# A change to a kernel

A Trainium2 kernel in raw Bass. Each change is traced through the code before it is run; then its result is given, and at the end why.

## The inputs

From the reference program:

~~~python
kernel_name = 'mk_vit_tower_d2_tok_img1024_r4_a0db8c'
~~~

The reference program's inputs, by name, type and shape:

~~~text
x: float32 [16, 3, 96, 96]
L0_tok_W_lin: float32 [256, 768]
L0_tok_b_lin: float32 [256]
L0_tok_class_token: float32 [1, 1, 256]
L0_tok_position_embeddings: float32 [1, 37, 256]
L0_attn_norm1_w: float32 [256]
L0_attn_norm2_w: float32 [256]
L0_attn_g_wq: float32 [256, 256]
L0_attn_g_kv_down: float32 [256, 64]
L0_attn_g_k_up: float32 [64, 64]
L0_attn_g_v_up: float32 [64, 64]
L0_attn_g_wo: float32 [256, 256]
L0_attn_l_wq: float32 [256, 256]
L0_attn_l_wk: float32 [256, 64]
L0_attn_l_wv: float32 [256, 64]
L0_attn_l_wo: float32 [256, 256]
L0_ffn_gate_w: float32 [32, 256]
L0_ffn_gate_bias: float32 [32]
L0_ffn_expert_gate: float32 [32, 128, 256]
L0_ffn_expert_up: float32 [32, 128, 256]
L0_ffn_expert_down: float32 [32, 256, 128]
L0_ffn_shared_gate: float32 [256, 256]
L0_ffn_shared_up: float32 [256, 256]
L0_ffn_shared_down: float32 [256, 256]
L1_attn_qkv_w: float32 [768, 256]
L1_attn_qkv_b: float32 [768]
L1_attn_out_w: float32 [256, 256]
L1_attn_out_b: float32 [256]
L1_ffn_w1: float32 [1024, 256]
L1_ffn_b1: float32 [1024]
L1_ffn_w2: float32 [256, 1024]
L1_ffn_b2: float32 [256]
~~~

## The kernel

This version passes the check below. Parts that the changes do not touch are left out, as marked.

~~~python
from contextlib import ExitStack
import concourse.bass as bass
from concourse import mybir
B = 16
PATCH, GRID = 16, 6
S = GRID * GRID + 1
T = B * S
D = 256
P = 128
C = D // P
KT = 3 * PATCH * PATCH // P
HEADS, KVH, HD = 16, 4, 16
# ... lines 13 to 16 left out
PAIRS = B // 2
# ... lines 18 to 21 left out
G4 = HEADS // KVH
# ... lines 23 to 70 left out
def program(nc, x, w_lin, consts, consts_bf, vecs, g_wq, g_down, g_k, g_v, g_wo, l_wq, l_wk, l_wv, l_wo,
# ... lines 72 to 74 left out
    with ExitStack() as ctx:
        def sb(name, shape, dt=f32):
            return ctx.enter_context(nc.sbuf_tensor(name, shape, dt))
        def sem(name):
            return ctx.enter_context(nc.semaphore(name))
# ... lines 80 to 93 left out
        OT = C * T
# ... lines 95 to 109 left out
        ars0 = sb("ars0", [P, T])
        var = sb("var", [P, T])
        nt = sb("nt", [P, T])
# ... lines 113 to 117 left out
        ot4 = region[:, 0:OT].rearrange("p (c t) -> p c t", c=C)
# ... lines 119 to 129 left out
        mx = sb("mx", [P, 2, HEADS])
        ot = sb("ot", [P, C, T])
        sig = sb("sig", [P, TT, EXPERTS])
        choice = sb("choice", [P, TT, EXPERTS])
        masked = sb("masked", [P, TT, EXPERTS])
        repl = sb("repl", [P, TT, EXPERTS])
        wts = sb("wts", [P, TT, EXPERTS])
        top = sb("top", [P, TT, GROUPS, 8])
        gsum = sb("gsum", [P, TT, GROUPS])
        grank = sb("grank", [P, TT, GROUPS])
        ahead = sb("ahead", [P, TT, GROUPS, 2 * GROUPS])
        wsum = sb("wsum", [P, TT])
        zeros = sb("zeros", [P, HALF], bf16)
        wtr = sb("wtr", [P, TT, EXPERTS])
        xh = sb("xh", [P, C, T], f32r)
        xl = sb("xl", [P, C, T], f32r)
        kt = [z[:] for z in (ars0, var)]
        dg = xl[:].rearrange("p c t -> p (c t)").rearrange("p (k h s) -> p k h s", k=2, h=HEADS)
        NRING = 4
        ring_all = km[:].rearrange("p c i t -> p (c i t)")
        ring = [ring_all[:, i * EW:(i + 1) * EW] for i in range(NRING)]
        split_all = sb("split_all", [P, 2 * NRING * EW], f32r)
        wh = [split_all[:, i * EW:(i + 1) * EW] for i in range(NRING)]
        wl = [split_all[:, (NRING + i) * EW:(NRING + i + 1) * EW] for i in range(NRING)]
        wb = sb("wb", [P, NRING, T])
        pairs_r = split_all[:, 0:P]
        PW = 2 * (T + D)
# ... lines 157 to 162 stand in the diff
                 [z[:].rearrange("p c t -> p (c t)") for z in (x0, sq)])]
        sg, gu, act = ra, rb, rt
        ah = sb("ah", [P, 2, HALF], f32r)
        al = sb("al", [P, 2, HALF], f32r)
        hidq = km[:].rearrange("p c i t -> p (c i t)").bitcast(bf16)[:, 0:FC * T].rearrange("p (c t) -> p c t", c=FC)
        xq = sq[:].rearrange("p c t -> p (c t)").bitcast(bf16)[:, 0:C * T].rearrange("p (c t) -> p c t", c=C)
        peak = sb("peak", [P, FC])
        pk = sb("pk", [P, 6])
        pk1 = sb("pk1", [P, 4])
        pkp = sb("pkp", [P, 2, PEAK_PARTS])
        scale = sb("scale", [P, 4])
        inv = sb("inv", [P, 4])
        sxw = sb("sxw", [P, 2])
        b1s = sb("b1s", [P, FC])
        eps = sb("eps", [P, 4])
        spare = sb("spare", [P, 16])
        rc = sb("rc", [P, G4 * S])
        omean = sb("omean", [P, C])
        outbc = sb("outbc", [P, C])
        outc_sb = w2_sb[:, 0:C * D].rearrange("p (c d) -> p c d", c=C)
        psum = ctx.enter_context(nc.psum_tensor("psum", [P, 8, 512], f32))
        ps = [psum[:, i, :] for i in range(8)]
        def const(name, rows=P):
            a, b = CONST_COLS[name]
            return cst[0:rows, a:b]
        def vector(name):
            a, b = VEC_COLS[name]
# ... lines 190 to 192 left out
        def half(hf):
            return slice(hf * HALF, (hf + 1) * HALF)
# ... lines 195 to 203 left out
        s_hx = sem("residuals_added")
# ... lines 205 to 220 left out
        s_var = sem("variance_summed")
        s_ars = sem("table_rsqrt_ready")
        s_xw = sem("tokens_weighted")
        s_xn = sem("normalised_ready")
        s_vread = sem("variance_ahead_of_the_experts_read")
        s_x0s = sem("attention_stream_normalised")
        s_x0 = sem("attention_stream_ready")
        s_lat = sem("latent_summed")
        s_latv = sem("latent_copied")
        s_proj = sem("qk_projected")
        s_qcp = sem("qk_copied")
        s_swap = sem("qk_rows_exchanged")
        s_rope = sem("rope_products_ready")
        s_rsum = sem("rope_summed")
        s_rscaled = sem("rope_scaled")
        s_qsq = sem("qk_squares_ready")
        s_qms = sem("qk_mean_square_summed")
        s_qars = sem("qk_table_rsqrt_ready")
        s_qars2 = sem("qk_table_rsqrt_squared")
        s_qk = sem("qk_ready")
        s_km = sem("key_variants_ready")
        s_kmv = sem("vector_key_variants_ready")
        s_vps = sem("values_projected")
        s_v = sem("values_copied")
        s_v0 = sem("first_values_of_an_attention_copied")
        s_s = sem("scores_summed")
# ... lines 247 to 252 stand in the diff
        s_wts = sem("weights_ready")
        s_wtr = sem("weights_transposed")
        s_wout = sem("weight_rows_stored")
        s_wb = [sem(f"weights_on_all_partitions{i}") for i in range(NRING)]
        s_xh = sem("token_high_parts_ready")
        s_xs = sem("tokens_split")
        s_wsh = sem("expert_high_parts_ready")
        s_wsl = sem("expert_low_parts_ready")
        s_g = sem("gate_summed")
        s_u = sem("up_summed")
        s_sg = sem("silu_ready")
        s_act = sem("weighted_activation_ready")
        s_ah = sem("activation_high_part_ready")
        s_alp = sem("shared_activation_low_part_ready")
        s_al = sem("activation_low_part_ready")
        s_down = sem("down_summed")
        s_outb = sem("output_bias_ready")
        s_wcen = sem("output_weights_centred")
        s_cb = sem("output_bias_in_the_centred_stream")
        s_wc = sem("centred_attention_projected")
        s_cp = sem("first_half_of_the_projection_copied")
        s_c0 = sem("first_half_of_the_centred_stream_ready")
        s_wu = sem("last_attention_projected")
        s_hn = sem("last_projection_copied")
        s_qkps = sem("last_qk_projected")
        s_qkev = sem("last_q_copied")
# ... lines 279 to 320 left out
        def _(sp):
# ... lines 322 to 325 left out
            sp.dma_start(nt[:, 0:NBF], consts_bf).then_inc(s_cst, 16)
# ... lines 327 to 342 left out
            sp.wait_ge(s_s, 2 * PAIRS)
# ... lines 344 to 350 left out
            def spread_weights(i, row):
                sp.dma_start(wb[:, i, :], row.broadcast_to([P, T])).then_inc(s_wb[i], 16)
# ... lines 353 to 380 left out
        def _(pool):
# ... lines 382 to 386 left out
            nc.gpsimd.memset(qt[:, :, T:TP], 0.0).then_inc(s_init, 1)
            nc.gpsimd.memset(e[:, :, EC:], 1.0).then_inc(s_init, 1)
            def norm_weighted(n, weight, factor):
                src = x0 if n == 1 else xc
                for hf in range(2):
                    if n == 1:
                        pool.wait_ge(s_x0, C * (hf + 1))
                    else:
                        pool.wait_ge(s_cent, chunk_count(n, hf, C - 1))
                    for c in range(C):
                        ins = nc.gpsimd.tensor_scalar(xn[:, c, half(hf)], src[:, c, half(hf)],
                                                      weight[:, c:c + 1], -0.5 * factor, ALU.mult, ALU.mult)
                    ins.then_inc(s_xw, 1)
            def rope_sums(a):
                for u in range(NPROJ):
                    n = a * NPROJ + u
                    pool.wait_ge(s_rope, n + 1)
                    if n >= 2:
                        pool.wait_ge(s_qk, n - 1)
                    nc.gpsimd.tensor_tensor(rt[:, u % 2, :], ra[:, u % 2, :], rb[:, u % 2, :], ALU.add)\
                        .then_inc(s_rsum, 1)
                    pool.wait_ge(s_rsum, n + 1)
                    pool.wait_ge(s_qars, n + 1)
                    nc.gpsimd.tensor_tensor(rt[:, u % 2, :], rt[:, u % 2, :], rs[:, u % 2, :], ALU.mult)\
                        .then_inc(s_rscaled, 1)
            own = [0]
            def link(ins):
# ... lines 414 to 440 stand in the diff
                    .then_inc(s_wsl, 1)
            def activation_low_part(n, j):
                pool.wait_ge(s_ah, n + 1)
                nc.gpsimd.tensor_tensor(al[:, j, :], act[:, j, :], ah[:, j, :].bitcast(f32), ALU.subtract)\
                    .then_inc(s_alp, 1)
            for i in range(3):
                low_part(i, i)
            activation_low_part(0, 0)
            low_part(3, 3)
            for n in range(1, 2 * SHARED):
                activation_low_part(n, n % 2)
            def quantise_piece(k):
                w, wq_ = ((w1_sb, w1q), (w2_sb, w2q))[k // WPIECES]
                cols = slice(k % WPIECES * WPIECE, (k % WPIECES + 1) * WPIECE)
                nc.gpsimd.tensor_scalar(w[:, cols], w[:, cols], inv[:, k // WPIECES:k // WPIECES + 1], ROUND,
                                        ALU.mult, ALU.add).then_inc(s_wqt, 1)
                pool.wait_ge(s_wqt, k + 1)
                nc.gpsimd.tensor_scalar(wq_[:].rearrange("p c n -> p (c n)")[:, cols], w[:, cols], 1.0, -ROUND,
                                        ALU.mult, ALU.add).then_inc(s_wq, 1)
            def clear_piece(k):
                cols = slice(k * VPIECE, (k + 1) * VPIECE)
                nc.gpsimd.memset(region[:, cols], 0.0).then_inc(s_vz, 1)
            for u in range(NRING, UNITS):
                low_part(u, u % NRING)
                k = u - NRING
                if k == 0:
                    pool.wait_ge(s_sc, 1)
# ... lines 468 to 470 left out
                elif k < 2 * WPIECES + VPIECES:
                    clear_piece(k - 2 * WPIECES)
            for p in range(PAIRS):
                pool.wait_ge(s_mx, p + 1)
                if p >= 2:
                    pool.wait_ge(s_s, 2 * PAIRS + p - 1)
# ... lines 477 to 486 left out
        def _(act_e):
# ... lines 488 to 496 left out
            for k in range(KT):
# ... lines 498 to 501 left out
                if k:
                    nc.scalar.activation(pw_hi[i], w_lin_sb[:, k, :], ACT.Copy).then_inc(s_pwh, 1)
                for hf in range(2) if k else (1,):
                    nc.scalar.activation(px_hi[i][:, half(hf)], patches[:, k, half(hf)], ACT.Copy).then_inc(s_pxh, 1)
# ... lines 506 to 512 left out
            def norm(n, eps_at=0):
# ... lines 514 to 519 left out
                for hf in range(2):
# ... lines 521 to 523 left out
                    nc.scalar.activation(nt[:, half(hf)], ars[:, half(hf)], ACT.Square).then_inc(s_ars, 1)
# ... lines 525 to 528 left out
            def stream_rsqrt(hf):
# ... lines 530 to 532 left out
                nc.scalar.activation(nt[:, half(hf)], ars[:, half(hf)], ACT.Square).then_inc(s_ars, 1)
            def layer_norm_scale(hf):
                act_e.wait_ge(s_xn, hf + 1)
                nc.scalar.activation(var[:, half(hf)], ps[2 + hf][:, 0:HALF], ACT.Identity, bias=eps[:, 0:1])
                nc.scalar.activation(ars0[:, half(hf)], ps[2 + hf][:, 0:HALF], ACT.Abs_reciprocal_sqrt,
                                     bias=eps[:, 0:1]).then_inc(s_ars, 1)
            def latent_copied(hf):
                act_e.wait_ge(s_lat, hf + 1)
                nc.scalar.activation(latent[:, half(hf)], ps[2 + hf][0:LAT, 0:HALF], ACT.Copy).then_inc(s_latv, 1)
            def key_variants(a, hf):
                act_e.wait_ge(s_qk, a * NPROJ + QK_UNITS.index((2, hf)) + 1)
                if a == 1:
                    act_e.wait_ge(s_s, PAIRS)
                for g in range(ACT_VARIANTS):
                    ins = nc.scalar.activation(km[:, 0, g, half(hf)], sq[:, 0, half(hf)], ACT.Copy,
                                               scale=const("onehot4")[:, g:g + 1])
                ins.then_inc(s_km, 1)
            def qk_units(a):
                for u in range(NPROJ + 1):
# ... lines 552 to 558 left out
                    if u < NPROJ:
# ... lines 560 to 562 left out
                        nc.scalar.activation(qcopy[:, u % 2, :], ps[PROJ_BANKS[u % 3]][:, 0:HALF], ACT.Copy)\
# ... lines 564 to 573 left out
                        act_e.wait_ge(s_qars, m + 1)
                        nc.scalar.activation(rs2[:, (u - 1) % 2, :], rs[:, (u - 1) % 2, :], ACT.Square)\
                            .then_inc(s_qars2, 1)
                    if u >= 2 and QK_UNITS[u - 2][0] == 2:
                        key_variants(a, QK_UNITS[u - 2][1])
            def last_query_variants(hf):
                for c in range(C):
                    for g in range(4):
                        ins = nc.scalar.activation(qvar[hf][c][:, g, :], qt[:, c, half(hf)], ACT.Copy,
                                                   scale=const("onehot4")[:, g:g + 1])
                ins.then_inc(s_qvar, 1)
            def second_values_copied(a):
                if a == 0:
                    act_e.wait_ge(s_vz, 1)
                act_e.wait_ge(s_vps, 2 * a + 2)
                for g in range(2):
                    rows = slice(64 * g, 64 * g + S)
                    ins = nc.scalar.activation(v4[rows, HB:B, :, g, :],
                                               ps[2][rows, :].rearrange("p (i h d) -> p i h d", i=HB, h=KVH),
                                               ACT.Copy)
                ins.then_inc(s_v, 1)
            def exponentials(a, p):
                n = a * PAIRS + p
                act_e.wait_ge(s_s, n + 1)
                if n >= 2:
                    act_e.wait_ge(s_o, n - 1)
                sb0 = score_bank(a, p)
# ... lines 601 to 611 stand in the diff
                    load_table(ACT.Abs_reciprocal_sqrt)
                    stream_squares(0)
                    stream_rsqrt(0)
                    stream_squares(1)
                qk_units(a)
                load_table(ACT.Exp)
                attention(a)
            def high_part(u, i, r, reused=True):
                act_e.wait_ge(s_ring[i], r * 16 + 16)
                if reused:
                    act_e.wait_ge(s_down, 2 * (u - NRING + 1))
                    act_e.wait_ge(s_wsl, u - NRING + 1)
                nc.scalar.activation(wh[i], ring[i], ACT.Copy).then_inc(s_wsh, 1)
            AHEAD = 2
            load_table(ACT.Abs_reciprocal_sqrt)
            for i in range(2):
                high_part(i, i, 0, False)
            norm(2)
            load_table(ACT.Sigmoid)
            for hf in range(2):
                act_e.wait_ge(s_xn, 4 + hf + 1)
                nc.scalar.activation(xh[:, :, half(hf)], xn[:, :, half(hf)], ACT.Copy, scale=-0.5).then_inc(s_xh, 1)
                if hf == 0:
                    high_part(2, 2, 0, False)
            act_e.wait_ge(s_log, 1)
            nc.scalar.activation(sig[:].rearrange("p t n -> p (t n)"), ps[6][:, 0:TT * EXPERTS], ACT.Sigmoid, scale=-0.5)\
                .then_inc(s_sig, 1)
            load_table(ACT.Silu)
            def expert_unit(n, j, gate, bank=4):
# ... lines 641 to 643 left out
                nc.scalar.activation(ah[:, j, :], act[:, j, :], ACT.Copy).then_inc(s_ah, 1)
# ... lines 645 to 647 left out
            def rounded(n):
                act_e.wait_ge(s_act, n + 1)
                nc.scalar.activation(ah[:, n % 2, :], act[:, n % 2, :], ACT.Copy).then_inc(s_ah, 1)
# ... lines 651 to 681 left out
            def experts_copied(hf):
                act_e.wait_ge(s_down, 2 * UNITS - 2 + 2 * hf)
                nc.scalar.activation(h[:, 0, half(hf)], ps[hf][:, 0:HALF], ACT.Copy).then_inc(s_h, 1)
# ... lines 685 to 688 left out
            def rsqrt_of_half(hf):
# ... lines 690 to 692 left out
                nc.scalar.activation(nt[:, half(hf)], ars[:, half(hf)], ACT.Square).then_inc(s_ars, 1)
# ... lines 694 to 711 left out
            def last_values_copied(b):
                act_e.wait_ge(s_vps, 4 + b + 1)
                for j in range(2):
                    rows = slice(64 * j, 64 * j + S)
                    ins = nc.scalar.activation(v16[rows, 4 * b:4 * b + 4, :, j, :],
                                               ps[VALUE_BANKS[b]][rows, :].rearrange("p (i h d) -> p i h d", i=4, h=HEADS // 2),
                                               ACT.Copy, scale=-0.5)
# ... lines 719 to 722 left out
            def last_rsqrt(hf):
# ... lines 724 to 726 left out
                nc.scalar.activation(nt[:, half(hf)], ars[:, half(hf)], ACT.Square).then_inc(s_ars, 1)
# ... lines 728 to 735 left out
            for p in range(PAIRS - 1):
# ... lines 737 to 742 left out
            nc.scalar.activation(rt[:], psum[:, 2:4, 0:HALF], ACT.Copy).then_inc(s_cp, 1)
            exponentials(2, PAIRS - 1)
# ... lines 745 to 755 left out
            nc.scalar.activation(xn[:, :, half(1)], xn[:, :, half(1)], ACT.Copy, bias=ROUND, scale=inv[:, 2:3])\
# ... lines 757 to 769 left out
            for ch in range(ACT_CHUNKS):
                nc.scalar.activation(hid[:, ch, :], hid[:, ch, :], ACT.Copy, bias=ROUND, scale=inv[:, 3:4])\
# ... lines 772 to 776 left out
        def _(dve):
# ... lines 778 to 790 left out
            def norm_apply(n, count, eps_at=0, halves=range(2)):
                for hf in halves:
                    dve.wait_ge(s_ars, count + hf + 1)
                    t, y = nt[:, half(hf)], ars[:, half(hf)]
# ... lines 795 to 813 left out
            def scales_of(k, n, bank, count, factor=1.0, parts=1):
# ... lines 815 to 820 left out
                return nc.vector.reciprocal(inv[:, k:k + n], scale[:, k:k + n])
# ... lines 822 to 837 left out
                        nc.vector.tensor_tensor(images(ra[:, u % 2, :]), images(ps[PROJ_BANKS[u % 3]][:, 0:HALF]), cos,
                                                ALU.mult).then_inc(s_rope, 1)
                    if u == NPROJ:
                        first_values_copied(a)
                    if u >= 1:
                        w, k = u - 1, (u - 1) % 2
                        dve.wait_ge(s_qars2, n)
                        t = ps[MEAN_BANKS[w]][:, 0:HALF]
                        link(nc.vector.scalar_tensor_tensor(t, t, eps[:, 2:3], rs2[:, k, :], ALU.add, ALU.mult))
                        dve.wait_ge(s_rscaled, n)
                        j, hf = QK_UNITS[w]
                        dst = qt[:, j, half(hf)] if j < 2 else sq[:, 0, half(hf)]
                        ins = nc.vector.scalar_tensor_tensor(dst, t, -3.0, rt[:, k, :], ALU.add, ALU.mult)
                        ins.then_inc(s_qk, 1)
                    if u in (QK_UNITS.index((2, 0)) + 2, NPROJ):
                        hf = u // NPROJ
                        for g in range(ACT_VARIANTS, 4):
                            ins = nc.vector.tensor_scalar(km[:, 0, g, half(hf)], sq[:, 0, half(hf)],
                                                          const("onehot4")[:, g:g + 1], None, ALU.mult)
                        ins.then_inc(s_kmv, 1)
            def first_values_copied(a):
                if a == 0:
                    dve.wait_ge(s_vz, 1)
                dve.wait_ge(s_vps, 2 * a + 1)
                for g in range(2):
                    rows = slice(64 * g, 64 * g + S)
# ... lines 864 to 875 stand in the diff
                                        rc[:].rearrange("p (b c s) -> p b c s", b=2, c=C), ALU.mult).then_inc(s_on, 1)
            def normalise_outputs(p):
# ... lines 878 to 884 stand in the diff
                                        rc[:].rearrange("p (b c s) -> p b c s", b=2, c=C), ALU.mult).then_inc(s_on, 1)
            def stream_added(hf):
                dve.wait_ge(s_wo, hf + 1)
                dve.wait_ge(s_x0s, hf + 1)
                for c in range(C):
                    nc.vector.tensor_tensor(x0[:, c, half(hf)], x0[:, c, half(hf)], ps[2 - 2 * hf + c][:, 0:HALF], ALU.add)\
                        .then_inc(s_x0, 1)
            nc.vector.memset(zeros[:], 0.0).then_inc(s_zero, 1)
            for k in range(KT):
                i = k % PATCH_SLOTS
                if k == 0:
                    dve.wait_ge(s_x[0], 32)
                    nc.vector.tensor_copy(pw_hi[0], w_lin_sb[:, 0, :]).then_inc(s_pfirst, 1)
                    nc.vector.tensor_copy(px_hi[0][:, half(0)], patches[:, 0, half(0)]).then_inc(s_pfirst, 1)
                    dve.wait_ge(s_pfirst, 1)
                else:
                    dve.wait_ge(s_pwh, k)
                nc.vector.tensor_tensor(pw_lo[i], w_lin_sb[:, k, :], pw_hi[i].bitcast(f32), ALU.subtract).then_inc(s_pwl, 1)
                for hf in range(2):
                    if k == 0 and hf == 0:
                        dve.wait_ge(s_pfirst, 2)
                    else:
                        dve.wait_ge(s_pxh, 2 * k + hf)
                    nc.vector.tensor_tensor(px_lo[i][:, half(hf)], patches[:, k, half(hf)],
                                            px_hi[i][:, half(hf)].bitcast(f32), ALU.subtract).then_inc(s_pxl, 1)
            dve.wait_ge(s_cst, 48)
            nc.vector.tensor_copy(cstb[:], nt[:, 0:NBF]).then_inc(s_init, 1)
            link(nc.vector.tensor_tensor(posb[:].rearrange("p c s -> p (c s)"), vector("pos"), vector("base"),
                                         ALU.add))
            for hf in range(2):
                dve.wait_ge(s_tok, hf + 1)
                for c in range(C):
                    ins = nc.vector.tensor_tensor(
                        h[:, c, half(hf)].rearrange("p (b s) -> p b s", s=S),
                        ps[2 * c + hf][:, 0:HALF].rearrange("p (b s) -> p b s", s=S),
                        bc(posb[:, c, :].unsqueeze(1), [P, HB, S]), ALU.add)
                ins.then_inc(s_h, 1)
            centre(0)
            norm_apply(0, 0, 1)
            for a in range(2):
# ... lines 925 to 933 stand in the diff
                    weight_peak(0, 0)
                    weight_peak(0, 1)
                    norm_apply(1, 4, 2, (0,))
                    dve.wait_ge(s_obias, 2)
                    nc.vector.tensor_tensor(outbc[:], outb[:], bc(ps[7][:, 4:5], [P, C]), ALU.subtract).then_inc(s_outb, 1)
                    stream_added(1)
                    weight_peak(0, 2)
# ... lines 941 to 948 stand in the diff
                    for m in range(C):
                        y = h[:, m, half(hf)]
                        ins = nc.vector.tensor_tensor(y, y, ps[4 + 2 * m + hf][:, 0:HALF], ALU.add)
                    ins.then_inc(s_h, 1)
                    if hf == 0:
                        weight_peak(1, 1)
                        weight_peak(1, 2)
            centre(2)
            weight_peak(1, 3)
            weight_peaks()
            norm_apply(2, 6)
            for hf in range(2):
                dve.wait_ge(s_xh, hf + 1)
                nc.vector.scalar_tensor_tensor(xl[:, :, half(hf)], xn[:, :, half(hf)], -0.5,
                                               xh[:, :, half(hf)].bitcast(f32), ALU.mult, ALU.subtract).then_inc(s_xs, 1)
            dve.wait_ge(s_pkb, 1)
            nc.vector.tensor_reduce(pk1[:, 0:2], ps[7][:, 0:2 * P].rearrange("p (n c) -> p n c", n=2), AX.X, ALU.max)\
                .then_inc(s_pkr, 1)
            def shared_product(n, j):
                dve.wait_ge(s_sg, n + 1)
                dve.wait_ge(s_u, n + 1)
                nc.vector.tensor_tensor(act[:, j, :], sg[:, j, :], ps[5 + 2 * j][:, 0:HALF], ALU.mult).then_inc(s_act, 1)
            dve.wait_ge(s_sig, 1)
            bias = bc(vector("gate_bias").unsqueeze(1), [P, TT, EXPERTS])
            link(nc.vector.tensor_tensor(choice[:], sig[:], bias, ALU.add))
            for t in range(TT):
                for g in range(GROUPS):
# ... lines 976 to 1010 left out
            link(nc.vector.reciprocal(wsum[:], wsum[:]))
# ... lines 1012 to 1018 left out
            nc.vector.reciprocal(inv[:, 0:2], scale[:, 0:2]).then_inc(s_sc, 1)
# ... lines 1020 to 1047 left out
            for j in range(2):
                nc.vector.tensor_tensor(act[:, j, :], ps[4 + 2 * j][:, 0:HALF], wb[:, 2, half(j)], ALU.mult).then_inc(s_act, 1)
# ... lines 1050 to 1055 left out
            nc.vector.tensor_tensor(act[:, 0, :], ps[5][:, 0:HALF], wb[:, 3, half(0)], ALU.mult).then_inc(s_act, 1)
            dve.wait_ge(s_sg, 8)
            nc.vector.tensor_tensor(gu[:, 1, :], ps[7][:, 0:HALF], wb[:, 3, half(1)], ALU.mult).then_inc(s_mulc, 1)
# ... lines 1059 to 1065 left out
            with dve.Fori(1, UNITS // NRING) as r:
                for i in range(NRING):
                    dve.wait_ge(s_wb[i], r * 16 + (16 if i >= SHARED else 0))
                    for j in range(2):
                        expert_unit(r * (2 * NRING) + (2 * i + j), j, ps[6 + j][:, 0:HALF], wb[:, i, half(j)])
            for u in range(UNITS - 2, UNITS):
                dve.wait_ge(s_wb[u % NRING], u // NRING * 16)
            def row_of(n):
                u, hf = LAST_UNITS[n]
                return wb[:, u % NRING, half(hf)]
# ... lines 1076 to 1120 left out
            for p in range(PAIRS + 2):
                if p < PAIRS:
# ... lines 1123 to 1133 left out
            for hf in range(2):
                dve.wait_ge(s_ars, 10 + hf + 1)
                t, y = nt[:, half(hf)], ars[:, half(hf)]
# ... lines 1137 to 1182 left out
        def _(pe):
# ... lines 1184 to 1256 left out
            def row_scores(p):
                pe.wait_ge(s_kvar, p // (PAIRS // 2) + 1)
# ... lines 1259 to 1270 left out
            def scores(a, p):
                n = a * PAIRS + p
# ... lines 1273 to 1282 left out
                else:
                    pe.wait_ge(s_dg, p + 1)
                    pe.wait_ge(s_qvar, p // (PAIRS // 2) + 1)
                    if p >= 1:
                        pe.wait_ge(s_e, n)
                    for gp in range(2):
                        mm(ps[b0 + gp][0:ROWS, 0:HALFPOS * S], pairs_r[:, 0:ROWS],
                           dg[:, p % 2, gp * HALFPOS:(gp + 1) * HALFPOS, :].rearrange("p h s -> p (h s)"),
                           True, False)
                if a == 2:
                    hf = p // (PAIRS // 2)
                    for b in range(2):
                        for c in range(C):
                            cols = slice((2 * b + c) * 2 * S, (2 * b + c + 1) * 2 * S)
                            for r in range(2):
                                rows = slice(64 * r, 64 * r + 64)
                                for g in range(2):
                                    ins = mm(ps[b0 + r][64 * g:64 * g + S, cols].rearrange("p (v s) -> p v s", v=2),
                                             kt[c][rows, image(2 * p + b)],
                                             qvar[hf][c][rows, g:4:2, image(2 * p + b - hf * HB)], False, True)
                    ins.then_inc(s_s, 1)
                    return
                for b in range(2):
                    for kl in range(2):
                        at = (2 * b + kl) * C * S
                        for kp in range(2):
                            for gp in range(2):
                                cols, rows = image(2 * p + b), slice(64 * kp, 64 * kp + 64)
                                ins = mm(ps[b0 + kp][64 * gp:64 * gp + S, at:at + C * S].rearrange("p (c s) -> p c s", c=C),
                                         km[rows, 0, 2 * gp + kl, cols], qt[rows, :, cols], False, True)
                ins.then_inc(s_s, 1)
            def grouped_values(a, p):
# ... lines 1315 to 1321 stand in the diff
                        mm(ps[1 - p % 2][VP * kv:VP * (kv + 1), b * C * S:(b + 1) * C * S],
                           v4[0:ROWS, 2 * p + b, kv, :, :].rearrange("p g d -> p (g d)"),
                           ex[:, kv // 2, b, kv % 2, :], True, True)
                for kv in range(KVH):
                    ins = mm(ps[1 - p % 2][VP * kv:VP * (kv + 1), G4 * S:2 * G4 * S].rearrange("p (b n) -> p b n", b=2),
                             const("pair_ones", ROWS), ex[:, kv // 2, :, kv % 2, :], True, True)
                ins.then_inc(s_o, 1)
# ... lines 1329 to 1335 stand in the diff
                        for j in range(4):
                            mm(ps[p % 2][VP * j:VP * (j + 1), (2 * b + c) * S:(2 * b + c + 1) * S],
                               v16[0:ROWS, 2 * p + b, 4 * c + j, :, :].rearrange("p g d -> p (g d)"),
                               ex[:, j // 2, b, c, j % 2, :], True, True)
                for j in range(4):
                    ins = mm(ps[p % 2][VP * j:VP * (j + 1), G4 * S:2 * G4 * S].rearrange("p (b c n) -> p b c n", b=2, c=C),
                             const("pair_ones", ROWS), ex[:, j // 2, :, :, j % 2, :], True, True)
# ... lines 1343 to 1349 stand in the diff
                        ins = mm(ps[bank][:, 0:HALF], wo_sb[:, c, m * P:(m + 1) * P],
                                 ot4[:, c, half(hf)], c == 0, c == C - 1)
                ins.then_inc(s_wo, 1)
            def stream_variance(hf):
                for c in range(C):
                    pe.wait_ge(s_sq, C * hf + c + 1)
                    ins = mm(ps[2 + hf][:, 0:HALF], const("mean"), sq[:, c, half(hf)], c == 0, c == C - 1)
                ins.then_inc(s_var, 1)
            def centred_projection(m):
                for c in range(C):
                    ins = mm(ps[2 + m][:, 0:HALF], outc_sb[:, c, m * P:(m + 1) * P], ot[:, c, half(0)], c == 0, c == C - 1)
                if m == C - 1:
                    ins.then_inc(s_wc, 1)
            def seed_projection(m):
                mm(ps[4 + m][:, 0:HALF], const("ident"), xc[:, m, half(1)], True, False)
            def add_projection(m, quarter):
                for c in range(C):
                    ins = mm(ps[4 + m][:, quarter * QUARTER:(quarter + 1) * QUARTER], outc_sb[:, c, m * P:(m + 1) * P],
                             ot[:, c, HALF + quarter * QUARTER:HALF + (quarter + 1) * QUARTER], False, c == C - 1)
                if quarter == 1:
                    ins.then_inc(s_wc, 1)
            def plain_projection(hf):
                for m in range(C):
                    for c in range(C):
                        ins = mm(ps[2 * hf + m][:, 0:HALF], outw_sb[:, c, m * P:(m + 1) * P], ot[:, c, half(hf)],
                                 c == 0, c == C - 1)
                ins.then_inc(s_wu, 1)
# ... lines 1377 to 1391 left out
            def attention(a):
                for p in range(PAIRS + 1):
                    if p == 1:
                        pe.wait_ge(s_rope, NPROJ * (a + 1))
                    if p == PAIRS // 2:
                        half_ready(a, 1)
                    if p < PAIRS:
                        scores(a, p)
                    if p >= 1:
# ... lines 1401 to 1408 left out
                        if p == 1 + PAIRS // 2:
                            pe.wait_ge(s_v, a + 1)
                        if p == PAIRS and a == 0:
                            project_grouped(0, 0)
                        grouped_values(a, p - 1)
            def last_value_sums(b, images=range(4)):
                if b >= 2:
                    pe.wait_ge(s_v, 2 + b - 1)
                for i in images:
                    at = (4 * b + i) * S
                    for k in range(C):
                        for j in range(2):
                            wv = qkv_sb[:, k, 2 * D:3 * D].rearrange("p (h g d) -> p h g d", g=2, d=HD)[:, :, j, :]
                            ins = mm(ps[VALUE_BANKS[b]][64 * j:64 * j + 64, i * P:(i + 1) * P]
                                     .rearrange("p (h d) -> p h d", d=HD),
                                     xn[:, k, at:at + 64], wv, k == 0, k == C - 1)
                if images[-1] == 3:
                    ins.then_inc(s_vps, 1)
            def last_attention():
                pe.wait_ge(s_qkev, 3)
                row_scores(0)
                pe.wait_ge(s_kev, 4)
                for b in range(2):
                    last_value_sums(b)
                row_scores(1)
                pe.wait_ge(s_qkev, 4)
                pe.wait_ge(s_kmr, 1)
                scores(2, 0)
                for p in range(PAIRS):
                    if p + 2 < PAIRS:
                        row_scores(p + 2)
# ... lines 1440 to 1446 stand in the diff
                    if p + 1 < PAIRS:
                        scores(2, p + 1)
                    if p < 4:
                        last_value_sums(2 + p // 2, (2 * (p % 2) + 1,))
                    if p % 2 == 0:
                        pe.wait_ge(s_v, 2 + p // 2 + 1)
                    weighted_values(p)
                    if p == PAIRS - 2:
                        pe.wait_ge(s_mx, PAIRS)
# ... lines 1456 to 1469 stand in the diff
                    pe.wait_ge(s_sq, 2 * C + 2 + c)
                    ins = mm(ps[7][:, 0:HALF], const("mean"), rs2[:, c, :], c == 0, c == C - 1)
                ins.then_inc(s_var, 1)
                plain_projection(0)
                pe.wait_ge(s_cp, 1)
                plain_projection(1)
            def peaks_spread(k, n, bank, count):
                pe.wait_ge(s_pk, count)
                for q in range(n):
                    ins = mm(ps[bank][:, q * P:(q + 1) * P], pk[:, k + q:k + q + 1].broadcast_to([P, P]), const("ident"),
                             True, True)
                ins.then_inc(s_pkb, 1)
            pe.wait_ge(s_zero, 1)
            keep_busy(7, START_BUSY, zeros[:, 0:P], zeros[:, 0:HALF])
            for k in range(KT):
                i = k % PATCH_SLOTS
                if k:
                    pe.wait_ge(s_pwh, k)
                for hf in range(2):
                    if k == 0 and hf == 0:
                        pe.wait_ge(s_pfirst, 2)
                    else:
                        pe.wait_ge(s_pxh, 2 * k + hf)
                    for c in range(C):
                        mm(ps[2 * c + hf][:, 0:HALF], pw_hi[i][:, c * P:(c + 1) * P], px_hi[i][:, half(hf)], k == 0, False)
                pe.wait_ge(s_pwl, k + 1)
# ... lines 1496 to 1797 left out
~~~

## The check

Each version is built for the chip and then run in the instruction-level simulator with its race detector on. The run must end, and the outputs must be finite and agree with the reference within bounds. A version can fail by a data race, a semaphore race, a deadlock, NaN or inf, wrong values, a read of memory that it has not written, or a refusal by the build. The simulator fills memory that was never written with NaN and refuses most reads of bytes that still belong to an earlier tile. The race detector takes semaphore waits and drains, with what follows from them, as order. Queue order serves between TensorE's matmuls and transposes, except in the row-tile case below; on another engine it does not order a compute instruction's write after an earlier compute instruction's read, whatever the distance. It also counts as data races, when nothing orders them, two engines on one PSUM bank and 32-partition quadrant, reads included; two matmuls from different row tiles of one tiling mode into one bank and quadrant; and two Pool instructions in which different Q7 cores both read or both write the same 16 partitions, the cores being counted from each operand's start partition. A wait on an engine's compute instruction covers its earlier compute instructions. Most reads of SBUF or PSUM bytes last written under another tensor's name are refused, padding included.

## Change 1, to the kernel above

~~~diff
--- before.py
+++ after.py
@@ -157,6 +157,9 @@
         pslot = [split_all[:, i * PW:(i + 1) * PW] for i in range(PATCH_SLOTS)]
         px_hi, px_lo = [s_[:, 0:T] for s_ in pslot], [s_[:, T:2 * T] for s_ in pslot]
         pw_hi, pw_lo = [s_[:, 2 * T:2 * T + D] for s_ in pslot], [s_[:, 2 * T + D:PW] for s_ in pslot]
+        SLOTS = 4
+        sums = wb[:, 0:2, :].rearrange("p j (k n) -> p (j k) n", k=SLOTS // 2)
+        rcs = wb[:, 2, :].rearrange("p (k n) -> p k n", k=SLOTS)
         wb_flat = wb[:].rearrange("p r t -> p (r t)")
         qvar = [[z.rearrange("p (g t) -> p g t", g=4) for z in zs] for zs in
                 ([wb_flat[:, c * C * T:(c + 1) * C * T] for c in range(C)],
@@ -247,6 +250,9 @@
         s_e = sem("exponentials_ready")
         s_o = sem("outputs_summed")
         s_on = sem("outputs_normalised")
+        s_gn = sem("grouped_outputs_normalised")
+        s_rc = sem("reciprocal_sums_ready")
+        s_num = sem("unnormalised_outputs_and_sums_copied")
         s_wo = sem("attention_projected")
         s_log = sem("router_logits_summed")
         s_sig = sem("router_scores_ready")
@@ -414,27 +420,52 @@
                 own[0] += 1
                 ins.then_inc(s_pool_own, 1)
                 pool.wait_ge(s_pool_own, own[0])
-            def layer_norm_stream(hf):
+            def normalise_grouped(a, p):
+                n = a * PAIRS + p
+                pool.wait_ge(s_rc, a * (PAIRS - 1) + p + 1)
+                nc.gpsimd.tensor_tensor(ot4[:, :, 2 * p * S:2 * (p + 1) * S].rearrange("p c (b s) -> p b c s", b=2),
+                                        sums[:, p % SLOTS, 0:G4 * S].rearrange("p (b c s) -> p b c s", b=2, c=C),
+                                        rcs[:, p % SLOTS, :].rearrange("p (b c s) -> p b c s", b=2, c=C), ALU.mult)\
+                    .then_inc(s_gn, 1)
+            def stream_newton(hf):
                 pool.wait_ge(s_ars, 2 + hf + 1)
                 y, v, t = ars0[:, half(hf)], var[:, half(hf)], nt[:, half(hf)]
                 link(nc.gpsimd.tensor_tensor(t, v, y, ALU.mult))
                 link(nc.gpsimd.tensor_tensor(t, t, y, ALU.mult))
+            def stream_factor(hf):
+                y, t = ars0[:, half(hf)], nt[:, half(hf)]
                 link(nc.gpsimd.tensor_scalar(t, t, -0.5, 1.5, ALU.mult, ALU.add))
                 link(nc.gpsimd.tensor_tensor(t, t, y, ALU.mult))
+            def stream_product(hf):
+                t = nt[:, half(hf)]
                 nc.gpsimd.tensor_tensor(x0[:, :, half(hf)], xc[:, :, half(hf)],
                                         t.unsqueeze(1).broadcast_to([P, C, HALF]), ALU.mult).then_inc(s_x0s, 1)
             pool.wait_ge(s_tok, 2)
             norm_weighted(0, vector("norm1"), (1.0 + RMS_EPS) ** -0.5)
             nc.gpsimd.memset(region[:, OT:OT + V4], 0.0).then_inc(s_vz, 1)
             rope_sums(0)
-            for hf in range(2):
-                layer_norm_stream(hf)
+            stream_newton(0)
+            normalise_grouped(0, 0)
+            stream_factor(0)
+            normalise_grouped(0, 1)
+            stream_product(0)
+            normalise_grouped(0, 2)
+            stream_newton(1)
+            normalise_grouped(0, 3)
+            stream_factor(1)
+            normalise_grouped(0, 4)
+            normalise_grouped(0, 5)
+            normalise_grouped(0, 6)
+            stream_product(1)
             norm_weighted(1, vector("norm2"), 1.0)
             rope_sums(1)
-            for hf in range(2):
-                for c in range(C):
+            for p in range(PAIRS - 1):
+                normalise_grouped(1, p)
+                if p < 2 * C:
+                    hf, c = p // C, p % C
                     ins = nc.gpsimd.tensor_tensor(h[:, c, half(hf)], h[:, c, half(hf)], x0[:, c, half(hf)], ALU.add)
-                ins.then_inc(s_hx, 1)
+                    if c == C - 1:
+                        ins.then_inc(s_hx, 1)
             def low_part(u, i):
                 pool.wait_ge(s_wsh, u + 1)
                 nc.gpsimd.tensor_tensor(wl[i], ring[i], wh[i].bitcast(f32), ALU.subtract)\
@@ -601,11 +632,22 @@
                 nc.scalar.activation(e[0:ROWS, p % 2, 0:EC].rearrange("p (k n) -> p k n", k=2),
                                      psum[0:ROWS, sb0:sb0 + 2, 0:HALFPOS * S], ACT.Exp,
                                      scale=HD ** -0.5 * (0.25 if a < 2 else 1.0)).then_inc(s_e, 1)
+            def outputs_copied(a, p):
+                n = a * PAIRS + p
+                act_e.wait_ge(s_o, n + 1)
+                if p >= SLOTS:
+                    act_e.wait_ge(s_gn, a * (PAIRS - 1) + p - SLOTS + 1)
+                elif a == 1:
+                    act_e.wait_ge(s_gn, PAIRS - 1)
+                nc.scalar.activation(sums[:, p % SLOTS, :], ps[1 - p % 2][:, 0:2 * G4 * S], ACT.Copy).then_inc(s_num, 1)
             def attention(a):
                 for p in range(PAIRS):
                     if p == 2:
                         second_values_copied(a)
+                    if p >= 2:
+                        outputs_copied(a, p - 2)
                     exponentials(a, p)
+                outputs_copied(a, PAIRS - 2)
             norm(0, eps_at=1)
             for a in range(2):
                 if a == 1:
@@ -864,12 +906,18 @@
                     ins = nc.vector.tensor_copy(v4[rows, 0:HB, :, g, :],
                                                 ps[3][rows, :].rearrange("p (i h d) -> p i h d", i=HB, h=KVH))
                 ins.then_inc(s_v0, 1)
-            def normalise_grouped(a, p):
+            def reciprocal_sums(a, p):
                 n = a * PAIRS + p
+                dve.wait_ge(s_num, a * (PAIRS - 1) + p + 1)
+                if p >= SLOTS:
+                    dve.wait_ge(s_gn, a * (PAIRS - 1) + p - SLOTS + 1)
+                elif a == 1:
+                    dve.wait_ge(s_gn, PAIRS - 1)
+                nc.vector.reciprocal(rcs[:, p % SLOTS, :], sums[:, p % SLOTS, G4 * S:2 * G4 * S]).then_inc(s_rc, 1)
+            def normalise_last(a):
+                p, n = PAIRS - 1, (a + 1) * PAIRS - 1
                 dve.wait_ge(s_o, n + 1)
                 bank = ps[1 - p % 2]
-                if n >= 1:
-                    dve.wait_ge(s_on, n)
                 link(nc.vector.reciprocal(rc[:], bank[:, G4 * S:2 * G4 * S]))
                 nc.vector.tensor_tensor(ot4[:, :, 2 * p * S:2 * (p + 1) * S].rearrange("p c (b s) -> p b c s", b=2),
                                         bank[:, 0:G4 * S].rearrange("p (b c s) -> p b c s", b=2, c=C),
@@ -878,7 +926,7 @@
                 n = 2 * PAIRS + p
                 dve.wait_ge(s_o, n + 1)
                 bank = ps[p % 2]
-                dve.wait_ge(s_on, n)
+                dve.wait_ge(s_on, 2 + p)
                 link(nc.vector.reciprocal(rc[:], bank[:, G4 * S:2 * G4 * S]))
                 nc.vector.tensor_tensor(ot[:, :, 2 * p * S:2 * (p + 1) * S].rearrange("p c (b s) -> p b c s", b=2),
                                         bank[:, 0:G4 * S].rearrange("p (b c s) -> p b c s", b=2, c=C),
@@ -925,9 +973,9 @@
                 qk_units(a)
                 if a == 0:
                     for p in range(PAIRS - 1):
-                        normalise_grouped(0, p)
+                        reciprocal_sums(0, p)
                     stream_added(0)
-                    normalise_grouped(0, PAIRS - 1)
+                    normalise_last(0)
                     dve.wait_ge(s_obias, 1)
                     nc.vector.tensor_tensor(outb[:], ps[6][:, 0:C], vector("out_b"), ALU.add).then_inc(s_outb, 1)
                     dve.wait_ge(s_ffw, 32)
@@ -941,8 +989,9 @@
                     weight_peak(0, 3)
                     weight_peak(1, 0)
                     continue
-                for p in range(PAIRS):
-                    normalise_grouped(1, p)
+                for p in range(PAIRS - 1):
+                    reciprocal_sums(1, p)
+                normalise_last(1)
                 for hf in range(2):
                     dve.wait_ge(s_wo, 2 + hf + 1)
                     dve.wait_ge(s_hx, hf + 1)
@@ -1315,7 +1364,7 @@
                 n = a * PAIRS + p
                 pe.wait_ge(s_e, n + 1)
                 if p >= 2:
-                    pe.wait_ge(s_on, n - 1)
+                    pe.wait_ge(s_num, a * (PAIRS - 1) + p - 1)
                 ex = e[0:ROWS, p % 2, 0:EC].rearrange("p (k b l n) -> p k b l n", k=2, b=2, l=2)
                 for b in range(2):
                     for kv in range(KVH):
@@ -1329,7 +1378,7 @@
             def weighted_values(p):
                 pe.wait_ge(s_e, 2 * PAIRS + p + 1)
                 if p >= 2:
-                    pe.wait_ge(s_on, 2 * PAIRS + p - 1)
+                    pe.wait_ge(s_on, 2 + p - 1)
                 ex = e[0:ROWS, p % 2, 0:EC].rearrange("p (r b c v n) -> p r b c v n", r=2, b=2, c=C, v=2)
                 for b in range(2):
                     for c in range(C):
@@ -1343,7 +1392,9 @@
                 ins.then_inc(s_o, 1)
             def project_grouped(a, hf):
                 pe.wait_ge(s_wo_w, 16 * (a + 1))
-                pe.wait_ge(s_on, a * PAIRS + PAIRS // 2 * (hf + 1))
+                pe.wait_ge(s_gn, a * (PAIRS - 1) + (PAIRS // 2, PAIRS - 1)[hf])
+                if hf == 1:
+                    pe.wait_ge(s_on, a + 1)
                 for m in range(C):
                     bank = 2 - 2 * hf + m if a == 0 else 4 + 2 * m + hf
                     for c in range(C):
@@ -1440,7 +1491,7 @@
                     if p in (PAIRS - 3, PAIRS - 2):
                         pe.wait_ge(s_v, 2 + p - 2)
                         pe.wait_ge(s_wcen, 2)
-                        pe.wait_ge(s_on, 2 * PAIRS + PAIRS // 2)
+                        pe.wait_ge(s_on, 2 + PAIRS // 2)
                         centred_projection(p - (PAIRS - 3))
                     if p < 4:
                         last_value_sums(2 + p // 2, (2 * (p % 2),))
@@ -1456,14 +1507,14 @@
                         pe.wait_ge(s_cb, 2)
                         seed_projection(0)
                 seed_projection(1)
-                pe.wait_ge(s_on, 3 * PAIRS - 2)
+                pe.wait_ge(s_on, 2 + PAIRS - 2)
                 add_projection(0, 0)
                 pe.wait_ge(s_sq, 2 * C + 1)
                 for c in range(C):
                     ins = mm(ps[6][:, 0:HALF], const("mean"), sq2[:, c, :], c == 0, c == C - 1)
                 ins.then_inc(s_var, 1)
                 add_projection(1, 0)
-                pe.wait_ge(s_on, 3 * PAIRS)
+                pe.wait_ge(s_on, 2 + PAIRS)
                 for m in range(C):
                     add_projection(m, 1)
                 for c in range(C):
~~~

### Trace

**Step 1. Hunks in order.**
- Views: `sums` is `wb[:, 0:2, :]` as four slots, and `rcs` is `wb[:, 2, :]` as four slots.
- Semaphores: `s_gn`, `s_rc`, `s_num`.
- Pool: `normalise_grouped`, the layer norm cut into `stream_newton`, `stream_factor` and `stream_product`, and the additions into `h` interleaved.
- ScalarE: `outputs_copied` moves PSUM banks 0/1 to `sums`.
- VectorE: `reciprocal_sums` for pairs 0-6 and `normalise_last` for pair 7. `s_on` is renumbered in `normalise_outputs`, and the call sites change.
- TensorE: `grouped_values` waits on `s_num`, `project_grouped` on `s_gn` and `s_on`. The waits of the last attention on `s_on` are renumbered.

**Step 2. Shapes.** S = 37, T = 592, HALF = 296, G4*S = 148. A row of `wb` holds 592 columns. Two rows cut by k = 2 give n = 296 = 2*G4*S, and j and k merge because 592 = 2*296. `rcs` gives 592/4 = 148 = G4*S. No memory is added. Pool's three operands are `ot4` (`region`), `sums` and `rcs`, all SBUF, which satisfies the Trainium skill's rule that GpSimd cannot touch PSUM. ScalarE may read PSUM, and 296 fp32 columns fit one bank. All operands start at partition 0, so the Q7 cores keep to their own partitions.

**Step 3. Who else owns `wb` meanwhile?** The printed users are `spread_weights` (DMA of router weights), the expert products and `qvar` of the last attention. Router weights need `h` after `s_wo` = 4, and that needs `s_gn` 14 and `s_on` 2. The last reads of `sums` and `rcs` therefore precede the DMA by a chain of waits. The reader and writer names agree: every byte is under `wb`. Each slot is written by `outputs_copied` or the reciprocal before its read. Omitted lines might hold another early use, and none is printed.

**Step 4. Slot reuse, attention 0.** `outputs_copied(0,p)` for p = 0..3 has no predecessor. For p = 4 it waits `s_gn` >= 1, the Pool product on slot 0. That product waited `s_rc` >= 1, so VectorE's read of slot 0 is covered too. For p = 6 it waits `s_gn` >= 3, which is pair 2, slot 2. `reciprocal_sums` carries the same waits for `rcs`. Attention 1, p = 0..3: both wait `s_gn` >= 7, all seven earlier products. At p = 4 the wait is 7 + 1 = 8, pair 0 of attention 1; at p = 6 it is 10, pair 2. The slots agree.

**Step 5. PSUM banks 0 and 1.** `grouped_values(a,p)` writes `ps[1 - p % 2]`. At p = 2 it needs the copy of pair 0: the wait is a*7 + 1, and that copy makes `s_num` a*7 + 1. At p = 7 it waits a*7 + 6, the copy of pair 5, same bank 0. Pair 7 is then read by VectorE from bank 0 while ScalarE may copy pair 6 from bank 1, a different bank.
- `project_grouped(0, 1)` writes banks 0 and 1. It waits `s_gn` >= 7, which implies the copy of pair 6 from bank 1, and `s_on` >= 1, which covers bank 0.
- `project_grouped(0, 0)` writes banks 2 and 3. Is VectorE's earlier read of `ps[3]` in `first_values_copied` still covered? `s_gn` >= 4 follows `s_rc` >= 4, a later VectorE instruction, so it is.

**Step 6. Does dropping `s_on` at `grouped_values` lose VectorE ordering?** The old wait at p = 2 also proved that VectorE had left `qk_units`. The new one follows ScalarE only. The banks written at p = 2 and 3 were already written at p = 0 and 1 without such a wait, so no new bank is exposed there. Score banks and `half_ready` are partly left out.

**Step 7. Removed wait in the VectorE block.** `if n >= 1: dve.wait_ge(s_on, n)` ordered the write of `rc` after the previous product's read. `normalise_last(0)` is the first printed use of `rc`. Before `normalise_last(1)`, `stream_added(1)` waits `s_wo` >= 2, whose projection waited `s_on` >= 1, so the read is ordered. `normalise_outputs(0)` waits `s_on` >= 2, covering `normalise_last(1)`; at p = 7 it waits 9, pair 6.

**Step 8. `s_on` numbering.** It counts 1 + 1 + 8 = 10. `weighted_values(2)` waits 3, which is pair 0 normalised; p = 7 waits 8, pair 5. The centred projection waits 6, pairs 0-3. `add_projection(0, 0)` waits 8, pairs 0-5, and the last wait is 10. All are reachable and sufficient. A wait on `s_on` in an unprinted line cannot be judged here.

**Step 9. Can the queues block each other in attention 0?** ScalarE at p = 2 waits `s_o` >= 1. TensorE issues scores 0, scores 1, values 0, scores 2, values 1, and values 0 needs only `s_e` >= 1. At p = 7 ScalarE copies pair 5, needing `s_o` 6 and `s_gn` 2, then computes exponential 7. TensorE's `project_grouped(0, 0)` stands before values 7 and needs `s_gn` 4. Pool reaches it after `stream_newton(1)`, which needs `s_ars` 4.

The call of `layer_norm_scale` is not printed, but the printed loop body places no call after `load_table(ACT.Exp)`, and its function needs the earlier table. VectorE runs reciprocals 0-6, with `s_num` 7 coming from the trailing `outputs_copied(a, PAIRS - 2)`. `stream_added(0)` then needs `s_wo` 1 and `s_x0s` 1, both free of `normalise_last`. The final values 7 need `s_num` 6. `stream_added(1)` needs `s_x0s` 2 after product 6. The chain runs out.

**Step 10. Attention 1.** Pool enters after `norm_weighted(1)`, which waits `s_x0` 4, and `rope_sums(1)`. ScalarE's `s_gn` >= 7 is already met. Products use `s_rc` 8..14. Additions to `h` occur at p = 0..3, and `s_hx` rises at p = 1 and p = 3, to 2 in all, as `dve.wait_ge(s_hx, hf + 1)` needs. `x0` is final because of the `s_x0` wait.

**Step 11. `ot4` columns.** The first Pool write to `region[:, 0:OT]` follows `s_tok` 2, after the patch matmuls. In attention 1 Pool's write could meet `project_grouped(0, 1)` reading. `s_rc` >= 8 comes from VectorE after its wait `s_wo` >= 2, so that read is done. Half 0 is pairs 0-3: `s_gn` a*7 + 4. Half 1 is `s_gn` a*7 + 7 plus `s_on` a + 1, pair 7 being VectorE's.

**Step 12. Split layer norm.** Each read-after-write in `nt` is closed by `link`, and the interposed products do not touch `nt`, `ars0` or `var`. ScalarE's later Square into `nt` follows `s_x0s` through `s_x0`, the squares and `s_var`, for each half.

**Step 13. Weighing.** No fault is found in the printed lines. The riskiest new access is ScalarE's overwrite of a `sums` slot that Pool and VectorE both read, closed by `act_e.wait_ge(s_gn, a * (PAIRS - 1) + p - SLOTS + 1)`. What remains is an unprinted wait on `s_on`, or an unprinted use of `wb`. The forecast is a pass.

Verdict before the run: it passes the check (chance of passing: 83 in 100).

### Result

The version passed the check. It also gave the right result on a Trainium2 chip.

## Why change 1 passed

A near version failed with a semaphore race:

~~~text
SemaphoreRace: DVE (I-1424) increments semaphore 161:outputs_normalised from 15 to 16 and is not ordered after PE (I-2891)'s wait for it >= 12, which can be met by Pool (I-339) (incremented it to 12) and also by this update: on hardware the wait may pass after either.
~~~

From that version to this one (the hunks that bear on the fault; 7 others are left out):

~~~diff
--- before.py
+++ after.py
@@ -426,5 +427,5 @@
                                         sums[:, p % SLOTS, 0:G4 * S].rearrange("p (b c s) -> p b c s", b=2, c=C),
                                         rcs[:, p % SLOTS, :].rearrange("p (b c s) -> p b c s", b=2, c=C), ALU.mult)\
-                    .then_inc(s_on, 1)
+                    .then_inc(s_gn, 1)
             def stream_newton(hf):
                 pool.wait_ge(s_ars, 2 + hf + 1)
@@ -907,6 +910,8 @@
                 n = a * PAIRS + p
                 dve.wait_ge(s_num, a * (PAIRS - 1) + p + 1)
-                if n >= SLOTS:
-                    dve.wait_ge(s_on, n - SLOTS + 1)
+                if p >= SLOTS:
+                    dve.wait_ge(s_gn, a * (PAIRS - 1) + p - SLOTS + 1)
+                elif a == 1:
+                    dve.wait_ge(s_gn, PAIRS - 1)
                 nc.vector.reciprocal(rcs[:, p % SLOTS, :], sums[:, p % SLOTS, G4 * S:2 * G4 * S]).then_inc(s_rc, 1)
             def normalise_last(a):
@@ -1388,5 +1393,7 @@
             def project_grouped(a, hf):
                 pe.wait_ge(s_wo_w, 16 * (a + 1))
-                pe.wait_ge(s_on, a * PAIRS + PAIRS // 2 * (hf + 1))
+                pe.wait_ge(s_gn, a * (PAIRS - 1) + (PAIRS // 2, PAIRS - 1)[hf])
+                if hf == 1:
+                    pe.wait_ge(s_on, a + 1)
                 for m in range(C):
                     bank = 2 - 2 * hf + m if a == 0 else 4 + 2 * m + hf
~~~

The rule, from the message: a wait must not be satisfiable by different increments that nothing orders.

The easiest place to break is `project_grouped(1, 0)`. In the near version Pool's products and VectorE's `normalise_last` both raised `s_on`: 7 + 1 in attention 0, then Pool to 15 and VectorE to 16. The wait `a * PAIRS + PAIRS // 2 * (hf + 1)` gives 12 for a = 1, hf = 0, which fits the message; Pool's product of pair 3 brings 12. VectorE's last reciprocal waited only `n - SLOTS + 1` = 11, and `normalise_last(1)` then waited on `s_o`, not on Pool's later products. Its increment could thus be the twelfth, releasing TensorE before pair 3 is in `ot4`. Attention 0 escapes: `project_grouped(0, 0)` precedes the values that `normalise_last(0)` needs.

Here `.then_inc(s_gn, 1)` gives Pool its own count, 14 in all, and `s_on` belongs to VectorE, 1 + 1 + 8. The wait `a * (PAIRS - 1) + (PAIRS // 2, PAIRS - 1)[hf]` is 11 for a = 1, hf = 0, met only by that product; `pe.wait_ge(s_on, a + 1)` adds pair 7 for hf = 1. In the kernel before the change VectorE alone made these printed increments of `s_on`. No chip run of the near version is shown.

The trace in hindsight. The forecast was right. Steps 8 and 11 decided it, with the counts for `s_on` and `s_gn`, but no step asked whether two engines raise one semaphore, the risk the near version shows; step 13 named slot reuse instead. Step 5 is false in "while ScalarE may copy pair 6 from bank 1": `reciprocal_sums(a, 6)` waits `s_num` a*7 + 7, so that copy is complete before `normalise_last`. Step 9 says too little in "values 0 needs only `s_e` >= 1": `pe.wait_ge(s_rope, NPROJ * (a + 1))` stands before it at p = 1, and the lines just ahead of the call are not printed. Step 9 rested on the unprinted call of `layer_norm_scale`; steps 3, 6 and 8 left unprinted uses of `wb`, `half_ready` and waits on `s_on` open, which the pass settles for the simulator, and the correct chip result found no fault.

To carry over. When work counted by one semaphore is split between two engines, check for each wait whether the second engine's increment can come early and fill the count; separate semaphores close it here.
